# Reordered attention pipeline: per-group probability-transpose copies, value projection moved to the start of the next pair, token transposes split from the Gram products

A Trainium2 kernel in raw Bass, reviewed for correctness before it was run.

## The reference

~~~python
import numpy as np
import jax
import jax.numpy as jnp
def _softmax(x, axis=-1):
    return jax.nn.softmax(x, axis=axis)
def _gelu(x):
    return jax.nn.gelu(x, approximate=True)
def _silu(x):
    return jax.nn.silu(x)
def _sigmoid(x):
    return jax.nn.sigmoid(x)
def _layernorm(x, axis=-1, eps=1e-05):
    m = jnp.mean(x, axis=axis, keepdims=True)
    v = jnp.var(x, axis=axis, keepdims=True)
    return (x - m) / jnp.sqrt(v + eps)
def _scatter_add(tgt, idx, src, axis=0):
    return tgt.at[idx].add(src)
def _segment_sum(src, seg, n):
    return jax.ops.segment_sum(src, seg, n)
kernel_name = 'mk_early_fusion_d1_tok_img768_r4_2a2ab4'
def setup_inputs(seed: int=0):
    np.random.seed(seed)
    _w = jnp.asarray
    def _rec_inputs():
        import jax
        import jax.numpy as jnp
        _rk = jax.random.key(seed)
        x = -0.00016672 + 0.999947 * jax.random.normal(jax.random.fold_in(_rk, 1), (32, 3, 96, 96), jnp.float32)
        txt = -0.0020558 + 1.41328 * jax.random.normal(jax.random.fold_in(_rk, 2), (32, 128, 192), jnp.float32)
        return (x, txt)
    x, txt = _rec_inputs()
    def _L0_tok_setup():
        import jax, jax.numpy as jnp
        import numpy as np
        B, C, H, W = (64, 3, 96, 96)
        P = 16
        NH, NW = (H // P, W // P)
        N = NH * NW
        PATCH_DIM = C * P * P
        DIM = 192
        def _layernorm(x, g, b, eps=1e-05):
            mu = jnp.mean(x, axis=-1, keepdims=True)
            var = jnp.var(x, axis=-1, keepdims=True)
            return (x - mu) * jax.lax.rsqrt(var + eps) * g + b
        key = jax.random.key(seed)
        ks = jax.random.split(key, 8)
        img = jax.random.normal(ks[0], (B, C, H, W), dtype=jnp.float32)
        ln1_g = jnp.ones((PATCH_DIM,), jnp.float32)
        ln1_b = jnp.zeros((PATCH_DIM,), jnp.float32)
        W_lin = jax.random.normal(ks[1], (PATCH_DIM, DIM), jnp.float32) / np.sqrt(PATCH_DIM)
        b_lin = jnp.zeros((DIM,), jnp.float32)
        ln2_g = jnp.ones((DIM,), jnp.float32)
        ln2_b = jnp.zeros((DIM,), jnp.float32)
        pos_embedding = jax.random.normal(ks[2], (1, N + 1, DIM), jnp.float32)
        cls_token = jax.random.normal(ks[3], (1, 1, DIM), jnp.float32)
        return {'img': img, 'ln1_g': ln1_g, 'ln1_b': ln1_b, 'W_lin': W_lin, 'b_lin': b_lin, 'ln2_g': ln2_g, 'ln2_b': ln2_b, 'pos_embedding': pos_embedding, 'cls_token': cls_token}
    _L0_tok_all = _L0_tok_setup()
    _L0_tok_in = {k: v for k, v in _L0_tok_all.items() if k in ('ln1_g', 'ln1_b', 'W_lin', 'b_lin', 'ln2_g', 'ln2_b', 'pos_embedding', 'cls_token')}
    del _L0_tok_all
    def _L0_attn_setup():
        import jax, jax.numpy as jnp
        import numpy as np
        import math
        B, S, D = (4, 1024, 192)
        key = jax.random.key(seed)
        ks = jax.random.split(key, 7)
        sc = 0.02
        return {'x': jax.random.normal(ks[0], (B, S, D), dtype=jnp.float32), 'Wq': jax.random.normal(ks[1], (D, D), dtype=jnp.float32) * sc, 'bq': jax.random.normal(ks[2], (D,), dtype=jnp.float32) * sc, 'Wk': jax.random.normal(ks[3], (D, D), dtype=jnp.float32) * sc, 'bk': jax.random.normal(ks[4], (D,), dtype=jnp.float32) * sc, 'Wv': jax.random.normal(ks[5], (D, D), dtype=jnp.float32) * sc, 'bv': jax.random.normal(ks[6], (D,), dtype=jnp.float32) * sc}
    _L0_attn_all = _L0_attn_setup()
    _L0_attn_in = {k: v for k, v in _L0_attn_all.items() if k in ('Wq', 'bq', 'Wk', 'bk', 'Wv', 'bv')}
    del _L0_attn_all
    def _L0_ffn_setup():
        import jax, jax.numpy as jnp
        import numpy as np
        E = 192
        H = 12
        D = E // H
        HID = 768
        NEXP = 4
        TOPK = 2
        EPS = 1e-05
        def _ln(x, g, b):
            m = jnp.mean(x, axis=-1, keepdims=True)
            v = jnp.mean(jnp.square(x - m), axis=-1, keepdims=True)
            return (x - m) * jax.lax.rsqrt(v + EPS) * g + b
        key = jax.random.key(seed)
        ks = jax.random.split(key, 10)
        s = 0.02
        return {'x': jax.random.normal(ks[0], (8, 256, E), jnp.float32), 'ln1_g': jnp.ones((E,), jnp.float32), 'ln1_b': jnp.zeros((E,), jnp.float32), 'in_w': jax.random.normal(ks[1], (3 * E, E), jnp.float32) * s, 'in_b': jnp.zeros((3 * E,), jnp.float32), 'out_w': jax.random.normal(ks[2], (E, E), jnp.float32) * s, 'out_b': jnp.zeros((E,), jnp.float32), 'mlp_w1': jax.random.normal(ks[3], (E, HID), jnp.float32) * s, 'mlp_b1': jnp.zeros((HID,), jnp.float32), 'mlp_w2': jax.random.normal(ks[4], (HID, E), jnp.float32) * s, 'mlp_b2': jnp.zeros((E,), jnp.float32), 'ln2_g': jnp.ones((E,), jnp.float32), 'ln2_b': jnp.zeros((E,), jnp.float32), 'gate_w': jax.random.normal(ks[5], (NEXP, E), jnp.float32) * s, 'gate_b': jnp.zeros((NEXP,), jnp.float32), 'exp_w1': jax.random.normal(ks[6], (NEXP, E, HID), jnp.float32) * s, 'exp_b1': jnp.zeros((NEXP, HID), jnp.float32), 'exp_w2': jax.random.normal(ks[7], (NEXP, HID, E), jnp.float32) * s, 'exp_b2': jnp.zeros((NEXP, E), jnp.float32)}
    _L0_ffn_all = _L0_ffn_setup()
    _L0_ffn_in = {k: v for k, v in _L0_ffn_all.items() if k in ('ln1_g', 'ln1_b', 'in_w', 'in_b', 'out_w', 'out_b', 'mlp_w1', 'mlp_b1', 'mlp_w2', 'mlp_b2', 'ln2_g', 'ln2_b', 'gate_w', 'gate_b', 'exp_w1', 'exp_b1', 'exp_w2', 'exp_b2')}
    del _L0_ffn_all
    return {'x': x, 'txt': txt, 'L0_tok_ln1_g': _L0_tok_in['ln1_g'], 'L0_tok_ln1_b': _L0_tok_in['ln1_b'], 'L0_tok_W_lin': _L0_tok_in['W_lin'], 'L0_tok_b_lin': _L0_tok_in['b_lin'], 'L0_tok_ln2_g': _L0_tok_in['ln2_g'], 'L0_tok_ln2_b': _L0_tok_in['ln2_b'], 'L0_tok_pos_embedding': _L0_tok_in['pos_embedding'], 'L0_tok_cls_token': _L0_tok_in['cls_token'], 'L0_attn_Wq': _L0_attn_in['Wq'], 'L0_attn_bq': _L0_attn_in['bq'], 'L0_attn_Wk': _L0_attn_in['Wk'], 'L0_attn_bk': _L0_attn_in['bk'], 'L0_attn_Wv': _L0_attn_in['Wv'], 'L0_attn_bv': _L0_attn_in['bv'], 'L0_ffn_ln1_g': _L0_ffn_in['ln1_g'], 'L0_ffn_ln1_b': _L0_ffn_in['ln1_b'], 'L0_ffn_in_w': _L0_ffn_in['in_w'], 'L0_ffn_in_b': _L0_ffn_in['in_b'], 'L0_ffn_out_w': _L0_ffn_in['out_w'], 'L0_ffn_out_b': _L0_ffn_in['out_b'], 'L0_ffn_mlp_w1': _L0_ffn_in['mlp_w1'], 'L0_ffn_mlp_b1': _L0_ffn_in['mlp_b1'], 'L0_ffn_mlp_w2': _L0_ffn_in['mlp_w2'], 'L0_ffn_mlp_b2': _L0_ffn_in['mlp_b2'], 'L0_ffn_ln2_g': _L0_ffn_in['ln2_g'], 'L0_ffn_ln2_b': _L0_ffn_in['ln2_b'], 'L0_ffn_gate_w': _L0_ffn_in['gate_w'], 'L0_ffn_gate_b': _L0_ffn_in['gate_b'], 'L0_ffn_exp_w1': _L0_ffn_in['exp_w1'], 'L0_ffn_exp_b1': _L0_ffn_in['exp_b1'], 'L0_ffn_exp_w2': _L0_ffn_in['exp_w2'], 'L0_ffn_exp_b2': _L0_ffn_in['exp_b2']}
def reference(x, txt, L0_tok_ln1_g, L0_tok_ln1_b, L0_tok_W_lin, L0_tok_b_lin, L0_tok_ln2_g, L0_tok_ln2_b, L0_tok_pos_embedding, L0_tok_cls_token, L0_attn_Wq, L0_attn_bq, L0_attn_Wk, L0_attn_bk, L0_attn_Wv, L0_attn_bv, L0_ffn_ln1_g, L0_ffn_ln1_b, L0_ffn_in_w, L0_ffn_in_b, L0_ffn_out_w, L0_ffn_out_b, L0_ffn_mlp_w1, L0_ffn_mlp_b1, L0_ffn_mlp_w2, L0_ffn_mlp_b2, L0_ffn_ln2_g, L0_ffn_ln2_b, L0_ffn_gate_w, L0_ffn_gate_b, L0_ffn_exp_w1, L0_ffn_exp_b1, L0_ffn_exp_w2, L0_ffn_exp_b2):
    import jax
    import jax.numpy as jnp
    def _L0_tok_ref(img, ln1_g, ln1_b, W_lin, b_lin, ln2_g, ln2_b, pos_embedding, cls_token):
        import jax, jax.numpy as jnp
        import numpy as np
        B, C, H, W = (64, 3, 96, 96)
        P = 16
        NH, NW = (H // P, W // P)
        N = NH * NW
        PATCH_DIM = C * P * P
        DIM = 192
        def _layernorm(x, g, b, eps=1e-05):
            mu = jnp.mean(x, axis=-1, keepdims=True)
            var = jnp.var(x, axis=-1, keepdims=True)
            return (x - mu) * jax.lax.rsqrt(var + eps) * g + b
        b = img.shape[0]
        x = img.reshape(b, C, NH, P, NW, P)
        x = jnp.transpose(x, (0, 2, 4, 3, 5, 1))
        x = x.reshape(b, N, PATCH_DIM)
        x = _layernorm(x, ln1_g, ln1_b)
        x = jnp.einsum('bnp,pd->bnd', x, W_lin) + b_lin
        x = _layernorm(x, ln2_g, ln2_b)
        cls = jnp.broadcast_to(cls_token, (b, 1, DIM))
        x = jnp.concatenate([cls, x], axis=1)
        x = x + pos_embedding[:, :N + 1]
        return x
    def _L0_attn_ref(x, Wq, bq, Wk, bk, Wv, bv):
        import jax, jax.numpy as jnp
        import numpy as np
        import math
        B, S, D = (4, 1024, 192)
        q = jnp.einsum('bsd,ed->bse', x, Wq) + bq
        k = jnp.einsum('bsd,ed->bse', x, Wk) + bk
        v = jnp.einsum('bsd,ed->bse', x, Wv) + bv
        scale = 1.0 / math.sqrt(x.shape[-1])
        scores = jnp.einsum('bsd,btd->bst', q, k) * scale
        return jnp.einsum('bst,btd->bsd', scores, v)
    def _L0_ffn_ref(x, ln1_g, ln1_b, in_w, in_b, out_w, out_b, mlp_w1, mlp_b1, mlp_w2, mlp_b2, ln2_g, ln2_b, gate_w, gate_b, exp_w1, exp_b1, exp_w2, exp_b2):
        import jax, jax.numpy as jnp
        import numpy as np
        E = 192
        H = 12
        D = E // H
        HID = 768
        NEXP = 4
        TOPK = 2
        EPS = 1e-05
        def _ln(x, g, b):
            m = jnp.mean(x, axis=-1, keepdims=True)
            v = jnp.mean(jnp.square(x - m), axis=-1, keepdims=True)
            return (x - m) * jax.lax.rsqrt(v + EPS) * g + b
        B, N, _ = x.shape
        h = _ln(x, ln1_g, ln1_b)
        qkv = h @ in_w.T + in_b
        q, k, v = jnp.split(qkv, 3, axis=-1)
        q = q.reshape(B, N, H, D)
        k = k.reshape(B, N, H, D)
        v = v.reshape(B, N, H, D)
        scores = jnp.einsum('bqhd,bkhd->bhqk', q, k) / jnp.sqrt(jnp.float32(D))
        attn = jax.nn.softmax(scores, axis=-1)
        ctx = jnp.einsum('bhqk,bkhd->bqhd', attn, v).reshape(B, N, E)
        x = x + ctx @ out_w.T + out_b
        x = x + jax.nn.gelu(x @ mlp_w1 + mlp_b1, approximate=False) @ mlp_w2 + mlp_b2
        xm = _ln(x, ln2_g, ln2_b)
        logits = xm @ gate_w.T + gate_b
        topv, topi = jax.lax.top_k(logits, TOPK)
        gates = jax.nn.softmax(topv, axis=-1)
        onehot = jax.nn.one_hot(topi, NEXP, dtype=x.dtype)
        comb = jnp.einsum('bnk,bnke->bne', gates, onehot)
        moe_out = jnp.zeros_like(x)
        for e in range(NEXP):
            he = jax.nn.gelu(xm @ exp_w1[e] + exp_b1[e], approximate=False)
            oe = he @ exp_w2[e] + exp_b2[e]
            moe_out = moe_out + comb[..., e:e + 1] * oe
        return x + moe_out
    h = _L0_tok_ref(x, L0_tok_ln1_g, L0_tok_ln1_b, L0_tok_W_lin, L0_tok_b_lin, L0_tok_ln2_g, L0_tok_ln2_b, L0_tok_pos_embedding, L0_tok_cls_token)
    h = jnp.concatenate([h, txt], axis=1)
    h = h + _L0_attn_ref(_layernorm(h, axis=-1), L0_attn_Wq, L0_attn_bq, L0_attn_Wk, L0_attn_bk, L0_attn_Wv, L0_attn_bv)
    h = h + _L0_ffn_ref(_layernorm(h, axis=-1), L0_ffn_ln1_g, L0_ffn_ln1_b, L0_ffn_in_w, L0_ffn_in_b, L0_ffn_out_w, L0_ffn_out_b, L0_ffn_mlp_w1, L0_ffn_mlp_b1, L0_ffn_mlp_w2, L0_ffn_mlp_b2, L0_ffn_ln2_g, L0_ffn_ln2_b, L0_ffn_gate_w, L0_ffn_gate_b, L0_ffn_exp_w1, L0_ffn_exp_b1, L0_ffn_exp_w2, L0_ffn_exp_b2)
    return h
_drawn_inputs = setup_inputs
def setup_inputs(seed=0):
    import zlib
    import numpy as np
    out = dict(_drawn_inputs(seed))
    spreads = {'L0_tok_ln1_g': (1.0, 0.2),
     'L0_tok_ln1_b': (0.0, 0.269),
     'L0_tok_b_lin': (0.0, 0.1),
     'L0_tok_ln2_g': (1.0, 0.2),
     'L0_tok_ln2_b': (0.0, 0.1),
     'L0_ffn_ln1_g': (1.0, 0.6),
     'L0_ffn_ln1_b': (0.0, 0.8),
     'L0_ffn_in_b': (0.0, 0.682),
     'L0_ffn_out_b': (0.0, 0.445),
     'L0_ffn_mlp_b1': (0.0, 0.549),
     'L0_ffn_mlp_b2': (0.0, 0.398),
     'L0_ffn_ln2_g': (1.0, 0.6),
     'L0_ffn_ln2_b': (0.0, 0.8),
     'L0_ffn_gate_b': (0.0, 0.412),
     'L0_ffn_exp_b1': (0.0, 0.8),
     'L0_ffn_exp_b2': (0.0, 0.289)}
    factors = {'L0_attn_bq': 2.724,
     'L0_attn_bk': 2.902,
     'L0_attn_bv': 2.884,
     'L0_ffn_in_w': 8.0,
     'L0_ffn_out_w': 4.411,
     'L0_ffn_exp_w1': 2.723}
    for name, (base, spread) in spreads.items():
        noise = np.random.default_rng([zlib.crc32(name.encode()), seed]).standard_normal(out[name].shape)
        drawn = base * np.exp(spread * noise) if base else spread * noise
        out[name] = jnp.asarray(drawn.astype(out[name].dtype))
    for name, factor in factors.items():
        out[name] = (out[name] * factor).astype(out[name].dtype)
    return out
~~~

## The kernel before

This version passed the check below.

Parts that the change does not touch are left out, as marked.

~~~python
from contextlib import ExitStack
import numpy as np
import concourse.bass as bass
from concourse import mybir
F32 = mybir.dt.float32
F32R = mybir.dt.float32r
ALU = mybir.AluOpType
ACT = mybir.ActivationFunctionType
AX_X = mybir.AxisListType.X
P = 128
B = 32
NPATCH = 36
NIMG = NPATCH + 1
NTXT = 128
S = NIMG + NTXT
D = 192
DA = D + 1
PD = 768
HID = 768
NH = 12
HD = D // NH
NE = 4
NF = NE + 1
PAIRS = B // 2
KP = PD // P
KH = HID // P
KD = (128, 64)
KA = (128, 65)
EPS = 1e-5
TB = 120
TG = 4
GT = TB * TG
GROUPS = B * S // GT
assert GROUPS * GT == B * S
PXW = NTXT + 64 + S
HEAD_SCALE = float(HD) ** -0.5
# ... lines 37 to 48 left out
def build_program(nc, a, out):
    ctx = ExitStack()
    def sem(name):
        return ctx.enter_context(nc.semaphore(name))
    def sb(stack, name, shape, dt=F32):
        return stack.enter_context(nc.sbuf_tensor(name, shape, dt))
    h1d = nc.dram_tensor("h1_scratch", [B, S, D], F32, kind="Internal").ap()
    x1d = nc.dram_tensor("x1_scratch", [B, S, D], F32, kind="Internal").ap()
    PS = ctx.enter_context(nc.psum_tensor("PS", [P, 8, 512], F32))
# ... lines 58 to 71 left out
    AT = sb(one, "AT", [P, 2, DA])
# ... lines 73 to 83 left out
    XP = sb(one, "XP", [P, PD])
    XN = sb(one, "XN", [P, PD])
    XNT = sb(one, "XNT", [P, KP, P])
    Y = sb(one, "Y", [P, D])
    Y2 = sb(one, "Y2", [P, D])
    H = sb(one, "H", [P, 3, D])
    XA = sb(one, "XA", [P, 3, DA])
    XAT = sb(one, "XAT", [P, 2, 2, D])
    GS = sb(one, "GS", [P, 2, 2, DA])
    T1 = sb(one, "T1", [P, 2, 2, D])
    PM = sb(one, "PM", [P, 2, 2, D])
    H1 = sb(one, "H1", [P, 3, D])
    U = sb(one, "U", [P, 3, D])
    UB = sb(one, "UB", [P, 3, D])
    Z = sb(one, "Z", [P, 3, D])
    ZT = sb(one, "ZT", [P, 2, 2, D])
    QK = sb(one, "QK", [P, 6, 2, D])
    VX = sb(one, "VX", [P, 2, 2, NH, 32])
    PX = sb(one, "PX", [P, 2, 3, PXW])
    PT = sb(one, "PT", [P, 6, 3, 2 * D])
    CT = sb(one, "CT", [P, 3, 3 * P])
    rec = sb(one, "rec", [P, 3, NH])
    CN = sb(one, "CN", [P, 3, D])
    CNT = sb(one, "CNT", [P, 2, 3 * P])
# ... lines 108 to 134 left out
    X = sb(two, "X", [TB, TG, D])
    HH = sb(two, "HH", [TB, TG, D])
    ACC = sb(two, "ACC", [TB, TG, D])
    X2 = sb(two, "X2", [TB, TG, D])
    Z2 = sb(two, "Z2", [TB, TG, D])
    XH = sb(two, "XH", [P, GT], F32R)
    XL = sb(two, "XL", [P, GT], F32R)
    XS = sb(two, "XS", [P, GT], F32R)
    GF = sb(two, "GF", [P, 3, GT])
    GH = sb(two, "GH", [P, 2, KH, GT], F32R)
    GL = sb(two, "GL", [P, 2, KH, GT], F32R)
# ... lines 146 to 194 left out
    max_ready = sem("max_ready")
    prob_ready = sem("prob_ready")
    probT_ps = sem("probT_ps")
    probT_dve_ready = sem("probT_dve_ready")
    probT_act_ready = sem("probT_act_ready")
    ctxT_ps = sem("ctxT_ps")
    ctxT_ready = sem("ctxT_ready")
# ... lines 202 to 232 left out
    out_stored = sem("out_stored")
    def probT_views(g):
        u, c = g // 3, g % 3
        t, half = u // 2, u % 2
# ... lines 237 to 242 left out
    NCONST = 49
    NVEC = 14
# ... lines 245 to 382 left out
            nc.gpsimd.tensor_tensor(rs[:, k - 1, 0:n], ve[:, k - 1, 0:n], eps_half[:, 0:n], ALU.pow).then_inc(rstd_ready, 1)
        def pre(j, x1_before):
            for k, n in ((1, 1), (2, 1), (3, 3), (4, 3), (5, 3)):
                rstd(j * 5, k, n)
            pool.wait_ge(u_ready, j + 1)
            if x1_before is not None:
                pool.wait_ge(x1_ready, x1_before)
            for t in range(3):
                last = nc.gpsimd.tensor_tensor(UB[:, t, :], U[:, t, :], ob[:, :], ALU.add)
            last.then_inc(ub_ready, 1)
        pre(0, None)
        with pool.Fori(0, PAIRS - 1) as i:
            pre(i + 1, i + 1)
        pool.wait_ge(x1_ready, PAIRS)
        nc.gpsimd.memset(onesf[:, :], 1.0).then_inc(phase_done, 1)
        nc.gpsimd.memset(tri[:, :, :], 1.0).then_inc(pool_step, 1)
        pool.wait_ge(pool_step, 5)
        nc.gpsimd.affine_select(out=tri[:, :, :], in_=tri[:, :, :], compare_op=ALU.is_gt, fill=0.0, base=0,
                                pattern=[[1, NE], [-1, NE]], channel_multiplier=0).then_inc(pool_step, 1)
        pool.wait_ge(pool_step, 6)
        with pool.Fori(0, GROUPS) as n:
            pool.wait_ge(var2_ready, n + 1)
            nc.gpsimd.tensor_tensor(rs2[:, :], ve2[:, :], eps_half[0:TB, 0:TG], ALU.pow).then_inc(rstd2_ready, 1)
            pool.wait_ge(out_stored, n * 16 + 1)
            nc.gpsimd.tensor_tensor(ACC[:, :, :], X2[:, :, :], HH[:, :, :], ALU.add).then_inc(acc_init, 1)
    @block.scalar
    def _(act):
        def copy(dst, src, scale=1.0):
            return nc.scalar.activation(dst, src, ACT.Copy, scale=scale)
        act.wait_ge(setup_ps, 1)
        copy(AT[:, 0, :], PS[:, 0, 0:DA], float(D) ** -0.5)
        copy(AT[0:65, 1, :], PS[0:65, 0, DA:2 * DA], float(D) ** -0.5).then_inc(setup_act, 1)
        act.wait_ge(setup_ps, 4)
        copy(vbT[:, 0, :], PS[:, 5, 0:P])
        copy(vbT[0:64, 1, :], PS[0:64, 5, P:2 * P]).then_inc(setup_act, 1)
        def transposed(dst, bank, rows, ready):
            copy(dst[:, 0, :, :], PS[:, bank, 0:2 * D].rearrange("p (b c) -> p b c", b=2))
            copy(dst[0:rows, 1, :, :], PS[0:rows, bank + 1, 0:2 * D].rearrange("p (b c) -> p b c", b=2)).then_inc(ready, 1)
        def exps(i, u):
            act.wait_ge(max_ready, i * 6 + u + 1)
            if u >= 2:
                act.wait_ge(probT_ps, i * 18 + 3 * (u - 2) + 3)
            for c in range(3):
                for r in range(2):
                    to = r * (NTXT + 64)
                    last = nc.scalar.activation(PX[:, u % 2, c, to:to + S], PS[:, 2 * (u % 2) + r, c * S:(c + 1) * S], ACT.Exp,
                                                bias=nb[:, u, 3 * r + c:3 * r + c + 1], scale=HEAD_SCALE)
            last.then_inc(prob_ready, 1)
        def probsT(i, u):
            for g in range(3 * u, 3 * u + 3):
                if g % 2:
                    act.wait_ge(probT_ps, i * 18 + g + 1)
                    copy(*probT_views(g)).then_inc(probT_act_ready, 1)
        def xnT(j):
            act.wait_ge(xnT_ps, j + 1)
            copy(XNT[:, 0:4, :], PS[:, 6, :].rearrange("p (k c) -> p k c", k=4))
            copy(XNT[:, 4:6, :], PS[:, 7, 0:2 * P].rearrange("p (k c) -> p k c", k=2)).then_inc(xnT_ready, 1)
        def xaT(j):
            act.wait_ge(xaT_ps, j + 1)
            transposed(XAT, 6, 65, xaT_ready)
        def lin_mat(j, step):
            dst, w = ((GS, DA), (T1, D), (PM, D))[step]
            for b in range(2):
                act.wait_ge(lin_mat_ps, j * 6 + 2 * step + b + 1)
                copy(dst[:, b, 0, 0:w], PS[:, 6 + b, 0:w])
                copy(dst[0:65, b, 1, 0:w], PS[0:65, 6 + b, w:2 * w]).then_inc(lin_mat_ready, 1)
        def zT(j):
            act.wait_ge(zT_ps, j + 1)
            transposed(ZT, 6, 64, zT_ready)
        def qk(j):
            for m in range(6):
                act.wait_ge(qk_ps, j * 6 + m + 1)
                nc.scalar.activation(QK[:, m, :, :], PS[:, 6 + m % 2, 0:2 * D].rearrange("p (b c) -> p b c", b=2),
                                     ACT.Identity, bias=qkb[:, m:m + 1], scale=1.0).then_inc(qk_ready, 1)
        def contextsT(i):
            for b in range(2):
                act.wait_ge(ctxT_ps, i * 3 + b + 1)
                src = PS[:, b, 0:2 * D].rearrange("p (c q) -> p c q", c=2)
                copy(CT[:, 0:2, P * b:P * b + P], src[:, :, 0:P])
                copy(CT[:, 0:2, 2 * P + 64 * b:2 * P + 64 * b + 64], src[:, :, P:D]).then_inc(ctxT_ready, 1)
            act.wait_ge(ctxT_ps, i * 3 + 3)
            src = PS[:, 2, 0:2 * D].rearrange("p (b q) -> p b q", b=2)
            copy(CT[:, 2, 0:2 * P].rearrange("p (b q) -> p b q", b=2), src[:, :, 0:P])
            copy(CT[:, 2, 2 * P:3 * P].rearrange("p (b q) -> p b q", b=2), src[:, :, P:D]).then_inc(ctxT_ready, 1)
        def normedT(i):
            act.wait_ge(cnT_ps, i + 1)
            copy(CNT[:, 0, :], PS[:, 0, 0:3 * P])
            copy(CNT[0:64, 1, :], PS[0:64, 1, 0:3 * P]).then_inc(cnT_ready, 1)
        def body(i, j):
            core, pre = i is not None, j is not None
            core and exps(i, 0)
            pre and xnT(j)
            core and exps(i, 1)
            core and probsT(i, 0)
            core and exps(i, 2)
            core and probsT(i, 1)
            pre and xaT(j)
            core and exps(i, 3)
            pre and lin_mat(j, 0)
            core and probsT(i, 2)
            core and exps(i, 4)
            pre and lin_mat(j, 1)
            core and probsT(i, 3)
            core and exps(i, 5)
            pre and lin_mat(j, 2)
            core and probsT(i, 4)
            core and probsT(i, 5)
            core and contextsT(i)
            pre and zT(j)
            core and normedT(i)
            pre and qk(j)
        body(None, 0)
        with act.Fori(0, PAIRS - 1) as i:
            body(i, i + 1)
        body(PAIRS - 1, None)
        act.wait_ge(x1_ready, PAIRS)
        nc.scalar.activation(ones33[:, :], ident[0:33, 0:TB], ACT.Copy, scale=0.0, bias=1.0).then_inc(phase_done, 1)
        act.wait_ge(vec_in, NVEC * 16)
        act.wait_ge(phase_done, 4)
        for f in range(NF):
            act.wait_ge(raw_in[f % 2], (f // 2 + 1) * 64)
            for k in range(2):
                nc.scalar.activation(w1r[:, f, 2 * k, :], rw1[:, f % 2, k, :], ACT.Copy, scale=(g2c[:, k:k + 1] if f else 1.0))
            copy(w2r[:, f, :, 0:D], rw2[:, f % 2, :, :]).then_inc(hi_ready, 1)
        def split_high(i, q):
            act.wait_ge(actT_ps, i * 2 + q + 1)
            copy(XH[:, :], PS[:, 0, 0:GT])
            copy(XS[0:64, :], PS[0:64, 1, 0:GT]).then_inc(actT_hi, 1)
        def gelus(n, slot):
            for m in range(KH):
                q = slot * KH + m
                act.wait_ge(up_ps, n * (NF * KH) + q + 1)
                act.wait_ge(hid_ready, n * (NF * KH) + q + 1)
                nc.scalar.activation(GF[:, q % 3, :], PS[:, 2 + q % 2, 0:GT], ACT.Gelu,
                                     bias=b1c[:, slot, m:m + 1], scale=1.0).then_inc(gelu_ready, 1)
        with act.Fori(0, GROUPS) as n:
            split_high(n, 0)
            gelus(n, 0)
            split_high(n, 1)
            act.wait_ge(ldiff_ready, n + 1)
            nc.scalar.activation(lex[:, :, :], ldf[:, :, :], ACT.Exp).then_inc(lexp_ready, 1)
            for slot in range(1, NF):
                gelus(n, slot)
    @block.vector
    def _(dve):
        steps = Steps(dve_step, dve)
        tt, ts, cp = nc.vector.tensor_tensor, nc.vector.tensor_scalar, nc.vector.tensor_copy
        stt = nc.vector.scalar_tensor_tensor
        dve.wait_ge(const_in, NCONST * 16)
        cp(lnp_rep[:, :, :], lnp_b[:, :].unsqueeze(2).to_broadcast([P, KP, P]))
        cp(fb_rep[:, 0, :], fb[:, 0:1].to_broadcast([P, P]))
        cp(fb_rep[0:64, 1, :], fb[0:64, 1:2].to_broadcast([64, P])).then_inc(setup_dve, 1)
        tt(b2m[:, :], b2m[:, :], clsb[:, :], ALU.add)
        dve.wait_ge(setup_ps, 3)
        tt(lin_bias[:, :], lin_bias[:, :], PS[:, 2, 0:D], ALU.add)
# ... lines 538 to 562 left out
            for t in range(n):
                last = ts(dst(t), src(t), mv[:, k - 1, t, 0:1], rs[:, k - 1, t:t + 1], ALU.subtract, ALU.mult)
            return last
        def patch_stats(j):
            dve.wait_ge(patches_in, j * 32 + 32)
            stats(j, 1, lambda c: XP[:, c * PD // 2:(c + 1) * PD // 2], 1, True)
        def patch_normed(j):
            normed(j, 1, lambda t: XP[:, :], lambda t: XN[:, :], 1).then_inc(xn_ready, 1)
        def token_stats(j):
            dve.wait_ge(tok_ps, j + 1)
            steps.link(tt(Y[:, :], PS[:, 6, 0:D], lin_bias[:, :], ALU.add))
            stats(j, 2, lambda t: Y[:, :], 1)
        def tokens(j):
            dve.wait_ge(rstd_ready, j * 5 + 2)
            steps.link(stt(Y2[:, :], Y[:, :], mv[:, 1, 0, 0:1], g2m[:, :], ALU.subtract, ALU.mult))
            steps.link(stt(H[:, 2, :], Y2[:, :], rs[:, 1, 0:1], b2m[:, :], ALU.mult, ALU.add))
            dve.wait_ge(txt_in, j * 16 + 16)
            stats(j, 3, lambda t: H[:, t, :], 3)
        def lin_in(j):
            normed(j, 3, lambda t: H[:, t, :], lambda t: XA[:, t, 0:D], 3).then_inc(xa_ready, 1)
        def lin_out(j):
            dve.wait_ge(lin_ps, j + 1)
            dve.wait_ge(h1_stored, j * 48 + 1)
            tt(H1[:, 0:2, :], PS[:, 6, 0:2 * D].rearrange("p (t d) -> p t d", t=2), H[:, 0:2, :], ALU.add)
            tt(H1[:, 2, :], PS[:, 7, 0:D], H[:, 2, :], ALU.add).then_inc(h1_ready, 1)
            dve.wait_ge(h1_ready, j + 1)
            stats(j, 4, lambda t: H1[:, t, :], 3)
        def u_stats(j, ub_before):
            if ub_before is not None:
                dve.wait_ge(ub_ready, ub_before)
            normed(j, 4, lambda t: H1[:, t, :], lambda t: U[:, t, :], 3).then_inc(u_ready, 1)
            dve.wait_ge(u_ready, j + 1)
            stats(j, 5, lambda t: U[:, t, :], 3)
        def z_out(j):
            normed(j, 5, lambda t: U[:, t, :], lambda t: Z[:, t, :], 3).then_inc(z_ready, 1)
        def values(j):
            dve.wait_ge(v_ps, j + 1)
            cp(VX[:, 0, :, :, 0:HD], PS[:, 6, 0:2 * D].rearrange("p (b h e) -> p b h e", b=2, h=NH))
            for r in range(2):
                dst = VX[64 * r:64 * r + NIMG, 1, :, :, 0:HD].rearrange("p b (g r) e -> p (b g) r e", r=2)[:, :, r, :]
                src = PS[0:NIMG, 7, 0:2 * D].rearrange("p (g r e) -> p g r e", r=2, e=HD)[:, :, r, :]
                last = cp(dst, src)
            last.then_inc(v_ready, 1)
        def maxima(i, u):
            dve.wait_ge(score_ps, i * 6 + u + 1)
            src = PS[:, 2 * (u % 2):2 * (u % 2) + 2, 0:3 * S].rearrange("p a (s k) -> p a s k", s=3)
            steps.link(nc.vector.tensor_reduce(mx[:, u, :].rearrange("p (a s) -> p a s", a=2), src, AX_X, ALU.max))
            ts(nb[:, u, :], mx[:, u, :], -HEAD_SCALE, None, ALU.mult).then_inc(max_ready, 1)
        def probsT(i, u):
            for g in range(3 * u, 3 * u + 3):
                if g % 2 == 0:
                    dve.wait_ge(probT_ps, i * 18 + g + 1)
                    cp(*probT_views(g)).then_inc(probT_dve_ready, 1)
        def contexts(i):
            for t in range(3):
                dve.wait_ge(ctx_ps, i * 3 + t + 1)
                src = PS[:, 3 + t, 0:NH * 32].rearrange("p (h e) -> p h e", h=NH)
                steps.link(nc.vector.reciprocal(rec[:, t, :], src[:, :, HD]))
                tt(CN[:, t, :].rearrange("p (h e) -> p h e", h=NH), src[:, :, 0:HD],
                   rec[:, t, :].unsqueeze(2).to_broadcast([P, NH, HD]), ALU.mult).then_inc(ctx_ready, 1)
        def x1_out(i):
            dve.wait_ge(proj_ps, i + 1)
            dve.wait_ge(ub_ready, i + 1)
            dve.wait_ge(x1_stored, i * 48 + 1)
            tt(X1[:, 0:2, :], PS[:, 2, 0:2 * D].rearrange("p (t d) -> p t d", t=2), UB[:, 0:2, :], ALU.add)
            tt(X1[:, 2, :], PS[:, 3, 0:D], UB[:, 2, :], ALU.add).then_inc(x1_ready, 1)
        def body(i, j):
            core, pre = i is not None, j is not None
            pre and patch_stats(j)
            core and maxima(i, 0)
            pre and patch_normed(j)
            core and maxima(i, 1)
            core and probsT(i, 0)
            core and maxima(i, 2)
            pre and token_stats(j)
            core and probsT(i, 1)
            pre and tokens(j)
            core and maxima(i, 3)
            pre and lin_in(j)
            core and probsT(i, 2)
            core and maxima(i, 4)
            core and probsT(i, 3)
            core and maxima(i, 5)
            core and probsT(i, 4)
            pre and lin_out(j)
            core and probsT(i, 5)
            pre and u_stats(j, j if core else None)
            pre and z_out(j)
            core and contexts(i)
            core and x1_out(i)
            pre and values(j)
        body(None, 0)
        before = steps.base + steps.k
        N_STEPS = 22
        with dve.Fori(0, PAIRS - 1) as i:
            steps.at(before + i * N_STEPS)
            body(i, i + 1)
            assert steps.k == N_STEPS, steps.k
        steps.at(before + (PAIRS - 1) * N_STEPS)
        body(PAIRS - 1, None)
        steps.at(steps.base + steps.k)
        dve.wait_ge(x1_stored, PAIRS * 48 + 1)
        dve.wait_ge(h1_stored, PAIRS * 48 + 1)
        steps.link(nc.vector.memset(b2r[:, :, :].bitcast(F32), 0.0))
        cp(comb[:, 0, 0:1], ident[0:TB, 0:1]).then_inc(phase_done, 2)
        dve.wait_ge(phase_done, 4)
        dve.wait_ge(vec_in, NVEC * 16)
        steps.link(cp(b2r[0:1, :, :], rb2[:, :, :]))
        tt(b2r[32:33, :, :], rb2[:, :, :], b2r[0:1, :, :].bitcast(F32), ALU.subtract)
        cp(b2rep[:, :, :], b2c[:, :].unsqueeze(2).to_broadcast([P, 2, P])).then_inc(bias_ready, 1)
        for k in range(2):
            steps.link(ts(gwr[:, 2 * k, :], gwf[:, k, :], g2c[:, k:k + 1], None, ALU.mult))
            stt(gwr[:, 2 * k + 1, :], gwf[:, k, :], g2c[:, k:k + 1], gwr[:, 2 * k, :].bitcast(F32), ALU.mult, ALU.subtract)
        for f in range(NF):
            dve.wait_ge(hi_ready, f + 1)
            for k in range(2):
                hi = w1r[:, f, 2 * k, :].bitcast(F32)
                if f:
                    stt(w1r[:, f, 2 * k + 1, :], rw1[:, f % 2, k, :], g2c[:, k:k + 1], hi, ALU.mult, ALU.subtract)
                else:
                    tt(w1r[:, f, 2 * k + 1, :], rw1[:, f % 2, k, :], hi, ALU.subtract)
            tt(w2r[:, f, :, D:2 * D], rw2[:, f % 2, :, :], w2r[:, f, :, 0:D].bitcast(F32), ALU.subtract).then_inc(lo_ready, 1)
        dve.wait_ge(bias_ps, NE + 2)
        tt(b1c[:, 1:NF, :], b1c[:, 1:NF, :], PS[:, 0, 0:NE * KH].rearrange("p (e k) -> p e k", e=NE), ALU.add)
        tt(gbb[:, :], gbb[:, :], PS[:, 1, 0:NE], ALU.add).then_inc(bias_ready, 1)
        cp(den[:, 0:1], ident[0:TB, 0:1]).then_inc(hid_ready, 3)
        cp(den[:, 1:2], ident[0:TB, 0:1]).then_inc(gelu_ready, 2)
        cp(den[:, 2:3], ident[0:TB, 0:1]).then_inc(down_read, 4)
        cp(den[:, 3:4], ident[0:TB, 0:1]).then_inc(out_stored, 1)
        def split_low(n, q):
            dve.wait_ge(actT_hi, n * 2 + q + 1)
            tt(XL[:, :], PS[:, 0, 0:GT], XH[:, :].bitcast(F32), ALU.subtract)
            tt(XS[64:P, :], PS[0:64, 1, 0:GT], XS[0:64, :].bitcast(F32), ALU.subtract).then_inc(actT_ready, 1)
        def hidden(n, slot):
            for m in range(KH):
                q = slot * KH + m
                dve.wait_ge(gelu_ready, n * (NF * KH) + q + 1 + 2)
                steps.link(cp(GH[:, slot % 2, m, :], GF[:, q % 3, :]))
                tt(GL[:, slot % 2, m, :], GF[:, q % 3, :], GH[:, slot % 2, m, :].bitcast(F32), ALU.subtract).then_inc(hid_ready, 1)
        def accumulate(n, slot):
            for t in range(TG):
# ... lines 704 to 708 left out
                if slot == NF - 1 and t == TG - 1:
                    dve.wait_ge(down_read, (n + 1) * (NF * TG) + 4)
                    cp(den[:, 0:1], den[:, 1:2]).then_inc(out_ready, 1)
        first = steps.base + steps.k
        N2 = 59
        with dve.Fori(0, GROUPS) as n:
# ... lines 715 to 721 left out
            steps.link(last)
            cp(den[:, 0:1], X2[:, 0, 0:1]).then_inc(down_read, 4)
            for t in range(TG):
                last = nc.vector.bn_stats(st2[:, t, :], X2[:, t, :])
# ... lines 726 to 766 left out
    def _(pe):
# ... lines 768 to 774 left out
            for k in range(2):
                last = mm(PS[0:KA[m], 0, m * DA:(m + 1) * DA], wka[0:KD[k], k, P * m:P * m + KA[m]], wqa[0:KD[k], k, :], k == 0, k == 1)
        last.then_inc(setup_ps, 1)
        pe.wait_ge(setup_dve, 1)
        for k in range(KP):
            last = mm(PS[:, 2, 0:D], lnp_rep[:, k, :], wlin[:, k, :], k == 0, k == KP - 1)
        last.then_inc(setup_ps, 1)
        for m in range(6):
            for k in range(2):
                mm(PS[:, 3, m:m + 1], wqk[0:KD[k], k, m, :, :], fb[0:KD[k], k:k + 1], k == 0, k == 1)
        for k in range(2):
            last = mm(PS[:, 4, 0:D], fb_rep[0:KD[k], k, :], wv[0:KD[k], k, :], k == 0, k == 1)
        last.then_inc(setup_ps, 1)
        pe.wait_ge(setup_dve, 2)
        tr(PS[:, 5, 0:P], vb[:, 0:P])
        tr(PS[0:64, 5, P:2 * P], vb[:, P:D]).then_inc(setup_ps, 1)
        pe.wait_ge(setup_act, 2)
        for k in range(2):
            last = mm(PS[:, 6, 0:D], vbT[0:KD[k], k, :], ow[0:KD[k], k, :], k == 0, k == 1)
        last.then_inc(setup_ps, 1)
        pe.wait_ge(attn_const_ready, 1)
        def transpose_set(x, bank, rows, ps):
            for k in range(2):
                w = rows[k]
                o = PS[0:w, bank + k, 0:2 * D].rearrange("p (b c) -> p b c", b=2)
                for b in range(2):
                    tr(o[:, b, 0:P], x[:, b, P * k:P * k + w])
                last = tr(o[:, :, P:D], x[:, 2, P * k:P * k + w])
            last.then_inc(ps, 1)
        def scores(i, u):
            t = u // 2
            if u == 1:
                pe.wait_ge(v_ready, i + 1)
            if u >= 2:
                pe.wait_ge(prob_ready, i * 6 + u - 1)
            for c in range(3):
                for r in range(2):
                    j = 2 * (u % 2) + r
                    bank, col = 2 * (u % 2) + r, c * S
                    q, k = QK[32 * j:32 * j + HD, 2 * c, :, :], QK[32 * j:32 * j + HD, 2 * c + 1, :, :]
                    spans = ((0, 0, S),) if r == 0 else ((0, P, NIMG), (NIMG, 0, NTXT))
                    for at, key, n in spans:
                        if t < 2:
                            last = mm(PS[:, bank, col + at:col + at + n], q[:, t, 0:P], k[:, t, key:key + n])
                        else:
                            for b in range(2):
                                last = mm(PS[64 * b:64 * b + 64, bank, col + at:col + at + n], q[:, b, P:D], k[:, b, key:key + n])
            last.then_inc(score_ps, 1)
        def transpose_probs(i, u):
            pe.wait_ge(prob_ready, i * 6 + u + 1)
            for c in range(3):
                g = 3 * u + c
                if g >= 2:
                    if g % 2:
                        pe.wait_ge(probT_act_ready, i * 9 + g // 2)
                    else:
                        pe.wait_ge(probT_dve_ready, i * 9 + g // 2)
                for slot, col in enumerate((0, PXW - NTXT, NTXT)):
                    last = tr(PS[:, 4 + g % 2, P * slot:P * slot + P], PX[:, u % 2, c, col:col + P])
                last.then_inc(probT_ps, 1)
        def patches_T(j, core):
            pe.wait_ge(xn_ready, j + 1)
            if core:
                pe.wait_ge(v_ready, j)
            for k in range(KP):
                last = tr(PS[:, 6 + k // 4, P * (k % 4):P * (k % 4) + P], XN[:, P * k:P * k + P])
            last.then_inc(xnT_ps, 1)
        def patch_tokens(j):
            pe.wait_ge(xnT_ready, j + 1)
            for k in range(KP):
                last = mm(PS[:, 6, 0:D], XNT[:, k, :], wlin[:, k, :], k == 0, k == KP - 1)
            last.then_inc(tok_ps, 1)
        def lin_gram(j):
            pe.wait_ge(xa_ready, j + 1)
            transpose_set(XA, 6, KA, xaT_ps)
            pe.wait_ge(xaT_ready, j + 1)
            for b in range(2):
                for m in range(2):
                    o = PS[0:KA[m], 6 + b, m * DA:(m + 1) * DA]
                    mm(o, XA[:, b, P * m:P * m + KA[m]], XA[:, b, :], True, False)
                    last = mm(o, XA[64 * b:64 * b + NIMG, 2, P * m:P * m + KA[m]], XA[64 * b:64 * b + NIMG, 2, :], False, True)
                last.then_inc(lin_mat_ps, 1)
        def lin_product(j, step):
            for b in range(2):
                pe.wait_ge(lin_mat_ready, j * 6 + 2 * step + b + 1)
                for m in range(2):
                    for k in range(2):
                        l = (GS[0:KA[k], b, k, P * m:P * m + KA[m]], AT[0:KA[k], k, P * m:P * m + KA[m]])[step]
                        r = (wva[0:KA[k], k, :], T1[0:KA[k], b, k, :])[step]
                        last = mm(PS[0:KA[m], 6 + b, m * D:(m + 1) * D], l, r, k == 0, k == 1)
                last.then_inc(lin_mat_ps, 1)
        def lin_tokens(j):
            pe.wait_ge(lin_mat_ready, j * 6 + 6)
            for b in range(2):
                for k in range(2):
                    mm(PS[:, 6, b * D:(b + 1) * D], XAT[0:KA[k], k, b, 0:P], PM[0:KA[k], b, k, :], k == 0, k == 1)
                for k in range(2):
                    last = mm(PS[64 * b:64 * b + 64, 7, 0:D], XAT[0:KA[k], k, b, P:D], PM[0:KA[k], b, k, :], k == 0, k == 1)
            last.then_inc(lin_ps, 1)
        def z_T(j):
            pe.wait_ge(z_ready, j + 1)
            transpose_set(Z, 6, KD, zT_ps)
        def queries_keys(j):
            pe.wait_ge(zT_ready, j + 1)
            for m in range(6):
                if m >= 2:
                    pe.wait_ge(qk_ready, j * 6 + m - 1)
                for k in range(2):
                    last = mm(PS[:, 6 + m % 2, 0:2 * D], wqk[0:KD[k], k, m, :, :], ZT[0:KD[k], k, :, :], k == 0, k == 1)
                last.then_inc(qk_ps, 1)
        def values(j):
            pe.wait_ge(qk_ready, j * 6 + 6)
            for b in range(2):
                for k in range(2):
                    mm(PS[:, 6, b * D:(b + 1) * D], ZT[0:KD[k], k, b, 0:P], wv[0:KD[k], k, :], k == 0, k == 1)
                for k in range(2):
                    last = mm(PS[0:NIMG, 7, b * D:(b + 1) * D], ZT[0:KD[k], k, b, P:P + NIMG], wv[0:KD[k], k, :], k == 0, k == 1)
            last.then_inc(v_ps, 1)
        def contexts_T(i):
            pe.wait_ge(v_ready, i + 1)
            pe.wait_ge(probT_act_ready, i * 9 + 9)
            pe.wait_ge(probT_dve_ready, i * 9 + 9)
            for c, b in ((0, 0), (1, 0), (0, 1), (1, 1), (2, 0), (2, 1)):
                bank, col = (b, c * D) if c < 2 else (2, b * D)
                for k in range(2):
                    for j in range(4):
                        half, r = j // 2, j % 2
                        rows = slice(0, P) if k == 0 else slice(64 * r, 64 * r + NIMG)
                        last = mm(PS[32 * j:32 * j + 32, bank, col:col + D], VX[rows, k, b, 4 * c + j, :],
                                  PT[rows, 3 * half + c, r if k == 0 else 2, D * b:D * b + D], k == 0, k == 1)
                if c == 1 or (c, b) == (2, 1):
                    last.then_inc(ctxT_ps, 1)
        def contexts(i):
            pe.wait_ge(ctxT_ready, i * 3 + 3)
            for t in range(3):
                for c in range(3):
                    last = tr(PS[:, 3 + t, P * c:P * c + P], CT[:, c, P * t:P * t + P])
                last.then_inc(ctx_ps, 1)
        def normed_T(i):
            for t in range(3):
                pe.wait_ge(ctx_ready, i * 3 + t + 1)
                for k in range(2):
                    last = tr(PS[0:KD[k], k, P * t:P * t + P], CN[:, t, P * k:P * k + KD[k]])
            last.then_inc(cnT_ps, 1)
        def project(i):
            pe.wait_ge(cnT_ready, i + 1)
            for t in range(3):
                o = PS[:, 2, t * D:(t + 1) * D] if t < 2 else PS[:, 3, 0:D]
                for k in range(2):
                    last = mm(o, CNT[0:KD[k], k, P * t:P * t + P], ow[0:KD[k], k, :], k == 0, k == 1)
            last.then_inc(proj_ps, 1)
        def body(i, j):
            core, pre = i is not None, j is not None
            core and scores(i, 0)
            core and scores(i, 1)
            pre and patches_T(j, core)
            core and transpose_probs(i, 0)
            core and scores(i, 2)
            pre and patch_tokens(j)
            core and transpose_probs(i, 1)
            core and scores(i, 3)
            core and transpose_probs(i, 2)
            pre and lin_gram(j)
            core and scores(i, 4)
            pre and lin_product(j, 0)
            core and transpose_probs(i, 3)
            core and scores(i, 5)
            pre and lin_product(j, 1)
            core and transpose_probs(i, 4)
            pre and lin_tokens(j)
            core and transpose_probs(i, 5)
            core and contexts_T(i)
            pre and z_T(j)
            core and contexts(i)
            core and normed_T(i)
            pre and queries_keys(j)
            core and project(i)
            pre and values(j)
        body(None, 0)
        with pe.Fori(0, PAIRS - 1) as i:
            body(i, i + 1)
        body(PAIRS - 1, None)
        pe.wait_ge(phase_done, 4)
        pe.wait_ge(bias_ready, 1)
        for f in range(NF):
            pe.wait_ge(raw_in[f % 2], (f // 2 + 1) * 64)
            if f == 0:
                for k in range(2):
                    last = mm(PS[:, 1, 0:NE], b2rep[0:KD[k], k, :], gwf[0:KD[k], k, :], k == 0, k == 1)
                last.then_inc(bias_ps, 1)
                continue
            for m in range(KH):
                c = (f - 1) * KH + m
                for k in range(2):
                    last = mm(PS[:, 0, c:c + 1], rw1[0:KD[k], f % 2, k, P * m:P * m + P], b2c[0:KD[k], k:k + 1], k == 0, k == 1)
            last.then_inc(bias_ps, 2 if f == NF - 1 else 1)
        pe.wait_ge(lo_ready, NF)
        pe.wait_ge(bias_ready, 2)
        pe.wait_ge(out_stored, 1)
        def transpose_group(x, ps):
            for t in range(TG):
                for k in range(2):
                    last = tr(PS[0:KD[k], k, TB * t:TB * t + TB], x[:, t, P * k:P * k + KD[k]], TB)
            last.then_inc(ps, 1)
        def up(n, slot):
            for m in range(KH):
                q = slot * KH + m
                o = PS[:, 2 + q % 2, 0:GT]
                w = w1r[:, slot, :, P * m:P * m + P]
                pe.wait_ge(gelu_ready, n * (NF * KH) + q + 1)
                mm(o, w[:, 0, :], XH[:, :], True, False)
                mm(o, w[:, 0, :], XL[:, :], False, False)
                mm(o, w[:, 1, :], XH[:, :], False, False)
                mm(o, w[:, 2, :], XS[:, :], False, False)
                mm(o, w[0:64, 3, :], XS[0:64, :], False, True).then_inc(up_ps, 1)
        def down(n, slot):
            for t in range(TG):
                bank = PS[0:TB, 4 + t, :]
                if t == 0:
                    pe.wait_ge(hid_ready, n * (NF * KH) + (slot + 1) * KH + 3)
                pe.wait_ge(down_read, n * (NF * TG) + slot * TG + t + 1)
                for k in range(KH):
                    mm(bank[:, 0:2 * D], GH[:, slot % 2, k, TB * t:TB * t + TB], w2r[:, slot, k, :], k == 0, False)
                    mm(bank[:, 0:D], GL[:, slot % 2, k, TB * t:TB * t + TB], w2r[:, slot, k, 0:D], False, False)
                mm(bank[:, 0:D], ones33[:, :], b2r[:, slot, :], False, True).then_inc(down_ps, 1)
        with pe.Fori(0, GROUPS) as n:
# ... lines 1001 to 1026 left out
_RENAMED = {
# ... lines 1028 to 1035 left out
_TRANSPOSED = {"WvT": "L0_attn_Wv", "in_wT": "L0_ffn_in_w", "out_wT": "L0_ffn_out_w", "gate_wT": "L0_ffn_gate_w"}
def kernel(**inputs):
# ... lines 1038 to 1051 left out
    for name, v in laid.items():
        arrays[f"in_{name}"] = v
        args[name] = nc.dram_tensor(f"in_{name}", v.shape, _mybir.dt.from_np(v.dtype), kind="ExternalInput").ap()
    out = nc.dram_tensor("out", (32, 165, 192), _mybir.dt.from_np(_np.dtype("float32")), kind="ExternalOutput").ap()
# ... lines 1056 to 1059 left out
~~~

## The change

The change re-interleaves the software pipeline that runs the attention core of pair i beside the pre-processing of pair i + 1. The copies out of the probability transposes are named group by group, so ACT and DVE can place each one next to the work it frees. `transpose_probs` can now issue part of a unit, and `tokens_T` is split from `lin_gram` so that the transposes start earlier. The value projection moves from the tail of the pre-processing to the head of the core, between `scores(i, 0)` and `scores(i, 1)`, so that PE starts a pair's scores without first waiting for the value path.

~~~diff
--- before.py
+++ after.py
@@ -427,13 +427,12 @@
                     to = r * (NTXT + 64)
                     last = nc.scalar.activation(PX[:, u % 2, c, to:to + S], PS[:, 2 * (u % 2) + r, c * S:(c + 1) * S], ACT.Exp,
                                                 bias=nb[:, u, 3 * r + c:3 * r + c + 1], scale=HEAD_SCALE)
             last.then_inc(prob_ready, 1)
-        def probsT(i, u):
-            for g in range(3 * u, 3 * u + 3):
-                if g % 2:
-                    act.wait_ge(probT_ps, i * 18 + g + 1)
-                    copy(*probT_views(g)).then_inc(probT_act_ready, 1)
+        def probsT(i, *gs):
+            for g in gs:
+                act.wait_ge(probT_ps, i * 18 + g + 1)
+                copy(*probT_views(g)).then_inc(probT_act_ready, 1)
         def xnT(j):
             act.wait_ge(xnT_ps, j + 1)
             copy(XNT[:, 0:4, :], PS[:, 6, :].rearrange("p (k c) -> p k c", k=4))
             copy(XNT[:, 4:6, :], PS[:, 7, 0:2 * P].rearrange("p (k c) -> p k c", k=2)).then_inc(xnT_ready, 1)
@@ -470,24 +469,25 @@
             copy(CNT[0:64, 1, :], PS[0:64, 1, 0:3 * P]).then_inc(cnT_ready, 1)
         def body(i, j):
             core, pre = i is not None, j is not None
             core and exps(i, 0)
+            core and exps(i, 1)
             pre and xnT(j)
-            core and exps(i, 1)
-            core and probsT(i, 0)
+            core and probsT(i, 1)
             core and exps(i, 2)
-            core and probsT(i, 1)
+            core and probsT(i, 3, 5)
+            core and exps(i, 3)
+            core and probsT(i, 7)
+            core and exps(i, 4)
+            core and probsT(i, 9, 11)
             pre and xaT(j)
-            core and exps(i, 3)
+            core and exps(i, 5)
             pre and lin_mat(j, 0)
-            core and probsT(i, 2)
-            core and exps(i, 4)
+            core and probsT(i, 13)
             pre and lin_mat(j, 1)
-            core and probsT(i, 3)
-            core and exps(i, 5)
+            core and probsT(i, 15)
             pre and lin_mat(j, 2)
-            core and probsT(i, 4)
-            core and probsT(i, 5)
+            core and probsT(i, 17)
             core and contextsT(i)
             pre and zT(j)
             core and normedT(i)
             pre and qk(j)
@@ -607,13 +607,12 @@
             dve.wait_ge(score_ps, i * 6 + u + 1)
             src = PS[:, 2 * (u % 2):2 * (u % 2) + 2, 0:3 * S].rearrange("p a (s k) -> p a s k", s=3)
             steps.link(nc.vector.tensor_reduce(mx[:, u, :].rearrange("p (a s) -> p a s", a=2), src, AX_X, ALU.max))
             ts(nb[:, u, :], mx[:, u, :], -HEAD_SCALE, None, ALU.mult).then_inc(max_ready, 1)
-        def probsT(i, u):
-            for g in range(3 * u, 3 * u + 3):
-                if g % 2 == 0:
-                    dve.wait_ge(probT_ps, i * 18 + g + 1)
-                    cp(*probT_views(g)).then_inc(probT_dve_ready, 1)
+        def probsT(i, *gs):
+            for g in gs:
+                dve.wait_ge(probT_ps, i * 18 + g + 1)
+                cp(*probT_views(g)).then_inc(probT_dve_ready, 1)
         def contexts(i):
             for t in range(3):
                 dve.wait_ge(ctx_ps, i * 3 + t + 1)
                 src = PS[:, 3 + t, 0:NH * 32].rearrange("p (h e) -> p h e", h=NH)
@@ -630,28 +629,29 @@
             core, pre = i is not None, j is not None
             pre and patch_stats(j)
             core and maxima(i, 0)
             pre and patch_normed(j)
+            core and values(i)
             core and maxima(i, 1)
             core and probsT(i, 0)
             core and maxima(i, 2)
+            core and probsT(i, 2)
             pre and token_stats(j)
-            core and probsT(i, 1)
+            core and probsT(i, 4)
             pre and tokens(j)
             core and maxima(i, 3)
+            core and probsT(i, 6)
             pre and lin_in(j)
-            core and probsT(i, 2)
+            core and probsT(i, 8)
             core and maxima(i, 4)
-            core and probsT(i, 3)
+            core and probsT(i, 10)
             core and maxima(i, 5)
-            core and probsT(i, 4)
+            core and probsT(i, 12, 14, 16)
             pre and lin_out(j)
-            core and probsT(i, 5)
             pre and u_stats(j, j if core else None)
             pre and z_out(j)
             core and contexts(i)
             core and x1_out(i)
-            pre and values(j)
         body(None, 0)
         before = steps.base + steps.k
         N_STEPS = 22
         with dve.Fori(0, PAIRS - 1) as i:
@@ -819,12 +819,13 @@
                         else:
                             for b in range(2):
                                 last = mm(PS[64 * b:64 * b + 64, bank, col + at:col + at + n], q[:, b, P:D], k[:, b, key:key + n])
             last.then_inc(score_ps, 1)
-        def transpose_probs(i, u):
-            pe.wait_ge(prob_ready, i * 6 + u + 1)
-            for c in range(3):
+        def transpose_probs(i, u, cs=range(3)):
+            for c in cs:
                 g = 3 * u + c
+                if c == 0:
+                    pe.wait_ge(prob_ready, i * 6 + u + 1)
                 if g >= 2:
                     if g % 2:
                         pe.wait_ge(probT_act_ready, i * 9 + g // 2)
                     else:
@@ -843,11 +844,12 @@
             pe.wait_ge(xnT_ready, j + 1)
             for k in range(KP):
                 last = mm(PS[:, 6, 0:D], XNT[:, k, :], wlin[:, k, :], k == 0, k == KP - 1)
             last.then_inc(tok_ps, 1)
-        def lin_gram(j):
+        def tokens_T(j):
             pe.wait_ge(xa_ready, j + 1)
             transpose_set(XA, 6, KA, xaT_ps)
+        def lin_gram(j):
             pe.wait_ge(xaT_ready, j + 1)
             for b in range(2):
                 for m in range(2):
                     o = PS[0:KA[m], 6 + b, m * DA:(m + 1) * DA]
@@ -925,32 +927,36 @@
             last.then_inc(proj_ps, 1)
         def body(i, j):
             core, pre = i is not None, j is not None
             core and scores(i, 0)
+            core and values(i)
             core and scores(i, 1)
             pre and patches_T(j, core)
-            core and transpose_probs(i, 0)
+            core and transpose_probs(i, 0, (0, 1))
             core and scores(i, 2)
+            core and transpose_probs(i, 0, (2,))
             pre and patch_tokens(j)
             core and transpose_probs(i, 1)
             core and scores(i, 3)
             core and transpose_probs(i, 2)
+            core and scores(i, 4)
+            core and transpose_probs(i, 3)
+            pre and tokens_T(j)
+            core and scores(i, 5)
             pre and lin_gram(j)
-            core and scores(i, 4)
+            core and transpose_probs(i, 4, (0, 1))
             pre and lin_product(j, 0)
-            core and transpose_probs(i, 3)
-            core and scores(i, 5)
+            core and transpose_probs(i, 4, (2,))
+            core and transpose_probs(i, 5, (0,))
             pre and lin_product(j, 1)
-            core and transpose_probs(i, 4)
+            core and transpose_probs(i, 5, (1, 2))
             pre and lin_tokens(j)
-            core and transpose_probs(i, 5)
             core and contexts_T(i)
+            core and contexts(i)
             pre and z_T(j)
-            core and contexts(i)
             core and normed_T(i)
             pre and queries_keys(j)
             core and project(i)
-            pre and values(j)
         body(None, 0)
         with pe.Fori(0, PAIRS - 1) as i:
             body(i, i + 1)
         body(PAIRS - 1, None)
~~~

## The check

The check is the build for the chip, then a run in the instruction-level simulator with its race detector on. The run must end, and the outputs must be finite and agree with the reference within bounds. The ways it can end:

A. it passes
B. a data race: two accesses to the same memory (SBUF, PSUM or DRAM) that nothing orders, a PSUM bank conflict among them
C. a semaphore race: a wait that different increments can meet, or an increment or clear that is not ordered with a wait and can change what the wait sees
D. deadlock or hang: instructions wait on each other for ever, whether the build finds the cycle, the simulator stops, or the run times out
E. NaN or inf turns up in an output or on the way
F. wrong values: finite, but they differ from the reference by more than the check allows
G. a read of memory that was never written or still holds another tile's data, or an access out of bounds
H. the build refuses the kernel: no space, an operand or instruction that the hardware rules do not allow, or a check of the builder such as low-precision accumulation
I. the chip stops the program with an error

## The review, before the run

**Moved value projection and QK.** This is the riskiest part.

ACT's `qk(j)` writes `QK[:, m, :, :]` for m = 0..5 and increments `qk_ready` after each. PE's `scores` reads `QK[32 * j:..., 2 * c, ...]` and `2 * c + 1` for c = 0..2, so every call needs all six slices.

`scores` has no wait on `qk_ready`. For u = 0 it has no wait at all: u == 1 waits `v_ready`, and u >= 2 waits `prob_ready`.

Before the change the order came from `values(j)`, last in PE's body, with `pe.wait_ge(qk_ready, j * 6 + 6)`. The next body's `scores(i, 0)` followed it in PE order. Now the body starts with `scores(i, 0)` and only then runs `values(i)`, so that wait comes after the reads.

The remaining waits do not cover it:
- `queries_keys(j)` waits `qk_ready >= j * 6 + m - 1`. The largest is m = 5, giving j*6 + 4, which covers slices 0..3 only.
- `project(i)` waits `cnT_ready`. ACT signals it in `normedT(i)`, which precedes `qk(j)` in ACT order, so it says nothing about slices 4 and 5.
- After `body(None, 0)` there is not even `project`. PE goes from `queries_keys(0)` into `scores(0, 0)`.

So the c = 2 matmuls of `scores(i, 0)` read `QK[:, 4]` and `QK[:, 5]` with nothing ordering them after ACT's writes. This holds for every pair, the first included. Six or so fp32 matmuls (c = 0, 1) run before the c = 2 reads, so in simulated time ACT may well finish first and the values may be right. A race detector that goes by semaphores still sees an unordered SBUF write and read.

**VX, ZT and banks 6/7 for the moved `values`.** These are safe.
- PE `values(i)` waits for all six qk evacuations before it overwrites banks 6/7.
- `patches_T` waits `v_ready >= j` = i + 1.
- DVE writes VX after `v_ps`, which follows `contexts_T(i - 1)` in PE order.
- The next `zT` write follows `zT_ps`, which comes after `values(i)`.
- `v_ready` gets one increment per pair, PAIRS in all.

**Banks 2/3.** Safe. `scores(i, 1)` waits `v_ready`. DVE issues `values(i)` after the previous `x1_out`, so the projection has been read.

**Banks 0/1 at `scores(i, 0)`.** Safe. `project` has waited for `cnT_ready`.

**Banks 4/5.** Safe. Odd g >= 3 waits `probT_act_ready >= i*9 + g//2`, and even g >= 2 waits the DVE counterpart. ACT copies 1, 3, ..., 17 and DVE copies 0, 2, ..., 16, nine each. Groups 0 and 1 follow the previous `contexts` through maxima and exps.

**Split `transpose_probs`.** Safe. The `prob_ready` wait sits at c == 0. The later slices (0, (2,)), (4, (2,)) and (5, (1, 2)) follow it in PE order.

**PX reuse.** Safe. `exps(i, u)` for u >= 2 waits `probT_ps >= i*18 + 3*(u-2) + 3`.

**Deadlock.** Each doubtful link was traced:
- g2 follows `scores(i, 2)` and needs DVE's copy of g0, which DVE does before `maxima(i, 2)`.
- g8 needs DVE's g6, after `maxima(i, 3)`; `scores(i, 3)` is already issued.
- g11 needs ACT's g9, after `exps(i, 4)`; that needs `maxima(i, 4)`, which follows DVE's g8.
- `exps(i, 5)` needs `scores(i, 5)`, which PE issues before it waits on `xaT_ready` in `lin_gram`.
- g15 and g17 need ACT's g13 and g15, which sit between the `lin_mat` steps in matching order.

No cycle was found.

**`tokens_T`/`lin_gram`.** Safe. `xa_ready` follows DVE's read of bank 6 in `token_stats`, and `xaT_ready` guards the Gram writes.

**`N_STEPS`.** The moved functions contain no dropped or added `steps.link`, so 22 still holds.

**Shapes and numerics.** Unchanged.

Least trust: `scores(i, 0)` placed ahead of the only complete `qk_ready` wait.

A 4%, B 89%, C 1%, D 2%, E 1%, F 1%, G 1%, H 0.5%, I 0.5%.

Forecast: B.

## The result

The version failed with a data race.

~~~text
RaceCondition: Single-core race (core 0)
WRITE(QK) without proper synchronization with prior op READ(QK) which is PE instruction #103, but this WRITE is only synchronized with PE instructions through #94.
Prior Instruction I-1966 :  PE Matmult out=[dt.float32@PS_set+330:[[4096, 128], [1, 165]]] in=[dt.float32@QK_set+1920:[[2304, 16], [1, 165]], dt.float32@QK_set+1536:[[2304, 16], [1, 128]]] start_tensor_calc=True stop_tensor_calc=True tile_size=(32, 128) tile_position=(0, 0) 
Current Instruction I-409 : ACT Activation wait:S[qk_ps]>=5 out=[dt.float32@QK_set+1536:[[2304, 128], [1, 384]]] in=[dt.float32@PS_set+3072:[[4096, 128], [1, 384]], dt.float32@qkb_set+4:[[6, 128], [1, 1]], 1, 0] func=ActivationFunctionType.Identity  update:S[qk_ready]++1
~~~

## The repair

A later version passed the same check. Against the failing version:

~~~diff
--- before.py
+++ after.py
@@ -797,18 +797,20 @@
             for k in range(2):
                 w = rows[k]
                 o = PS[0:w, bank + k, 0:2 * D].rearrange("p (b c) -> p b c", b=2)
                 for b in range(2):
                     tr(o[:, b, 0:P], x[:, b, P * k:P * k + w])
                 last = tr(o[:, :, P:D], x[:, 2, P * k:P * k + w])
             last.then_inc(ps, 1)
         def scores(i, u):
             t = u // 2
+            if u == 0:
+                pe.wait_ge(qk_ready, i * 6 + 6)
             if u == 1:
                 pe.wait_ge(v_ready, i + 1)
             if u >= 2:
                 pe.wait_ge(prob_ready, i * 6 + u - 1)
             for c in range(3):
                 for r in range(2):
                     j = 2 * (u % 2) + r
                     bank, col = 2 * (u % 2) + r, c * S
                     q, k = QK[32 * j:32 * j + HD, 2 * c, :, :], QK[32 * j:32 * j + HD, 2 * c + 1, :, :]
~~~

## Why

**The fault.** ACT's `qk(j)` fills the six slices of `QK` and increments `qk_ready` once per slice. `scores(i, 0)` on PE reads all six, slices `2 * c` and `2 * c + 1` for c = 0 to 2. In the failing version it has no wait for u = 0.

Before the change its order came from elsewhere. `values(j)` stood last in PE's body and begins with `pe.wait_ge(qk_ready, j * 6 + 6)`. PE reached the next body's `scores(i, 0)` only after that wait. The change removes `pre and values(j)` from the tail and puts `core and values(i)` after `core and scores(i, 0)`. The only wait for all six slices now follows the reads.

What remains is `pe.wait_ge(qk_ready, j * 6 + m - 1)` in `queries_keys`. At m = 5 it asks for j * 6 + 4, which covers slices 0 to 3. Slices 4 and 5 are unordered.

**The message.**
- A slice is 2 × 192 = 384 elements. `QK_set+1536` is slice 4 and `QK_set+1920` is slice 5.
- The write takes its input from `PS_set+3072`, which is bank 6, and its bias from `qkb_set+4`. It waits `S[qk_ps]>=5`. It is `qk(0)` at m = 4, in `body(None, 0)`, since for j = 1 the threshold would be 11.
- The read writes `PS_set+330`, column 2 × 165 of bank 0, with `tile_position=(0, 0)`. It is `scores(i, 0)` at c = 2, r = 0.

The write is synchronised with PE through #94, the last matmul of `queries_keys(0)` at m = 4, whose increment meets `qk_ps` >= 5. After it come two matmuls for m = 5 (#95, #96), three for c = 0 (#97 to #99), three for c = 1 (#100 to #102), and then c = 2, r = 0 as #103. So the read belongs to the first trip, i = 0.

The total agrees as well. There are 28 matmuls and transposes in the setup, counting two passes of its first loop, whose head is left out. The pre-processing up to `queries_keys` adds 56, and m = 0 to 4 add 10, which makes 94.

The tool calls the read the prior operation. So it recorded PE's read of slice 4 before ACT's write of it, in the reverse of the intended order; the message gives no times.

**The repair.** The one added condition, `if u == 0:` with `pe.wait_ge(qk_ready, i * 6 + 6)`, removes the fault. `qk(0)` to `qk(i)` raise `qk_ready` to exactly 6 × (i + 1), so PE starts the scores only when pair i's six slices are written. This orders the data and does not merely quiet the checker. It adds no cycle, because `qk(i)` waits only on `qk_ps`, which PE has already issued in `queries_keys(i)`. `values(i)` still follows `scores(i, 0)`, and its own `qk_ready` wait is now met on arrival.

No other line is touched. The named probability groups, the split `transpose_probs`, the separate `tokens_T` and the moved value copies all stay in the version that passed, so none of them fails this check.

**Not settled.** No run shows what the read returned, or whether later trips would have read the previous pair's slices 4 and 5. They lack the same order, but the run stopped at the first report.

## On a chip

Yes, it can do harm: PE may multiply slices 4 and 5 of `QK` before or while ACT writes them, giving wrong scores for two heads of unit 0, those of c = 2 with r = 0 and r = 1 (heads 8 and 9). `scores(i, 1)` is not exposed, because it follows the full `qk_ready` wait in `values(i)`. The Trainium skill's "Trainium Architecture — The Big Picture" says that engines run independently and that unsynchronised access to the same memory is a real hazard. How often the timing would go wrong on a chip is not shown.

## The review in hindsight

The review forecast B and named the cause. The deciding step was to take the wait inside the moved `values` call as the order for a different reader, and then test what was left: "The largest is m = 5, giving j*6 + 4, which covers slices 0..3 only." That points at slices 4 and 5 and the c = 2 matmuls, which is where the tool reported the race, in the first pair.

One side remark gets no support from the message. "ACT may well finish first and the values may be right" rests on the six matmuls before the c = 2 reads. The tool lists the read as prior to ACT's write of slice 4. The printed lines show no earlier writer of `QK`, so a read that really came first in the first trip would meet bytes never written; the message does not show what it returned. The letter was not affected.

## What to carry to other kernels

When a call that contains a semaphore wait is moved later on its engine, list every later instruction that was ordered only by that wait, including the head of the next loop trip. Compare the largest threshold still waited for with the number of slices the reader touches; here 4 of 6 were covered. Put the wait in the function that reads the data, as the repair does, so that moving some other call does not take it away. The repair waits at u == 0 alone; here the later units also follow the full `qk_ready` wait in `values(i)` on PE.
